# A change to a kernel

A Trainium2 kernel in raw Bass. Each change is traced through the code before it is run; then its result is given, and at the end why.

## The inputs

From the reference program:

~~~python
kernel_name = 'mk_audio_tower_d2_tok_audfeat2048_r4_244dca'
~~~

The reference program's inputs, by name, type and shape:

~~~text
x: float32 [64, 375, 1]
L0_tok_W: float32 [512, 128]
L0_tok_b: float32 [512]
L0_attn_Wq: float32 [512, 512]
L0_attn_Wk: float32 [512, 512]
L0_attn_Wv: float32 [512, 512]
L0_attn_Wp: float32 [512, 512]
L0_ffn_router_w: float32 [512, 16]
L0_ffn_gate_w: float32 [16, 512, 192]
L0_ffn_up_w: float32 [16, 512, 192]
L0_ffn_down_w: float32 [16, 192, 512]
L1_attn_Wq: float32 [512, 512]
L1_attn_Wk: float32 [512, 128]
L1_attn_Wv: float32 [512, 128]
L1_attn_Wo: float32 [512, 512]
L1_ffn_SU_ug: float32 [512]
L1_ffn_SU_dp: float32 [2048]
L1_ffn_Wscale_ug: float32 [4096]
L1_ffn_Wscale_dp: float32 [512]
L1_ffn_W_up: float32 [2048, 512]
L1_ffn_W_gate: float32 [2048, 512]
L1_ffn_W_down: float32 [512, 2048]
~~~

## The kernel

This version passes the check below. Parts that the changes do not touch are left out, as marked.

~~~python
from contextlib import ExitStack
import concourse.bass as bass
from concourse import mybir
F32, F32R, BF16 = mybir.dt.float32, mybir.dt.float32r, mybir.dt.bfloat16
I8, I16 = mybir.dt.int8, mybir.dt.int16
ALU = mybir.AluOpType
ACT = mybir.ActivationFunctionType
AX = mybir.AxisListType.X
P = 128
TILES = 2
TOK = TILES * P
T = 4
C = 512
# ... lines 14 to 26 left out
I = 2048
FC = I // P
# ... lines 29 to 32 left out
K_ID, K_H, K_REP, K_MASK, K_MNEG, K_REV = 0, 128, 256, 768, 832, 896
K_COLS = 912
class Order:
    def __init__(self, eng, sem):
        self.eng, self.sem, self.n, self.of = eng, sem, 0, [0] * TILES
    def mark(self, ins, tile=None):
        ins.then_inc(self.sem, 1)
        self.n += 1
        self.of = [self.n if tile in (None, t) else n for t, n in enumerate(self.of)]
    def settle(self, tile=None):
        self.eng.wait_ge(self.sem, self.n if tile is None else self.of[tile])
def tower(nc, patches, tok_w, tok_b, att_w, router, moe_gu, moe_dn, l1_w, vec_cols, ws_dp, ffn_w,
          down_w, consts, out):
    with ExitStack() as ctx:
        def sb(name, shape, dt=F32, scope=ctx):
            return scope.enter_context(nc.sbuf_tensor(f"s_{name}", shape, dt))
        def sem(name):
            return ctx.enter_context(nc.semaphore(name))
        bank = [ctx.enter_context(nc.psum_tensor(f"bank{i}", [P, 512], F32)) for i in range(8)]
        with ExitStack() as raw_scope:
            ffn_raw = sb("ffn_raw", [P, FC * FCH], F32, raw_scope)
# ... lines 54 to 60 left out
        sb("tail", [P, FC * FCH - MOE_F32])
        big_raw = sb("big_raw", [P, 4 * KC * C])
        with ExitStack() as raw_scope:
            wd_hi = sb("wd_hi", [P, 4, C], F32R, raw_scope)
            wd_lo = sb("wd_lo", [P, 4, C], F32R, raw_scope)
            half_rotated = sb("half_rotated", [P, 4, TOK], F32, raw_scope)
# ... lines 67 to 70 left out
        l1_raw = sb("l1_raw", [P, KC * QKV1 + KC * C])
# ... lines 72 to 77 left out
        con = sb("con", [P, K_REP])
        ident = con[:, K_ID:K_ID + P]
        rev = sb("rev", [P, E])
        xt_hi = sb("xt_hi", [P, KC, TOK], F32R)
        xt_lo = sb("xt_lo", [P, KC, TOK], F32R)
        ident_b = sb("ident_b", [P, P], BF16)
        had = sb("had", [P, P], F32R)
# ... lines 85 to 87 left out
        cols = sb("cols", [P, KC + 3 * FC])
        su_c = cols[:, 0:KC]
        sudp_c, wsu_c, wsg_c = (cols[:, KC + n * FC:KC + (n + 1) * FC] for n in range(3))
# ... lines 91 to 102 left out
        ld_l1, ld_down = sem("ld_l1"), sem("ld_down")
# ... lines 104 to 125 left out
        resth_ready, rest_ready = sem("resth_ready"), sem("rest_ready")
        gate_done, up_done, cb_done = sem("gate_done"), sem("up_done"), sem("cb_done")
        dn_done, fold_done = sem("dn_done"), sem("fold_done")
        silu_done, mul_done, h_raw, h_hi, h_ready = sem("silu_done"), sem("mul_done"), sem("h_raw"), sem("h_hi"), sem("h_ready")
        w1h_ready, w1_ready = sem("w1h_ready"), sem("w1_ready")
        qkv1_done, q1_ready, kv1_ready = sem("qkv1_done"), sem("q1_ready"), sem("kv1_ready")
# ... lines 132 to 145 stand in the diff
        with ExitStack() as s:
            B["gu_hi"] = [sb(f"gu_hi{j}", [P, KC, MAIN], F32R, s) for j in range(2)]
            B["gu_lo"] = [sb(f"gu_lo{j}", [P, KC, MAIN], F32R, s) for j in range(2)]
            B["rest_hi"] = sb("rest_hi", [P, KC, 2, 2, REST // 2], F32R, s)
            B["rest_lo"] = sb("rest_lo", [P, KC, 2, 2, REST // 2], F32R, s)
            with ExitStack() as s2:
                A["patches"] = sb("patches", [P, TOK], F32, s2)
# ... lines 153 to 161 left out
                A["by_pos"] = A["z"][:, 0, 0:TOK]
# ... lines 163 to 175 left out
            with ExitStack() as s2:
                B["dn_hi"] = sb("dn_hi", [P, 3, C], F32R, s2)
                B["dn_lo"] = sb("dn_lo", [P, 3, C], F32R, s2)
                B["silu"] = [sb(f"silu{j}", [P, TOK], F32, s2) for j in range(2)]
                B["hm"] = [sb(f"hm{j}", [P, TOK], F32, s2) for j in range(4)]
                B["sel"] = sb("sel", [P, E, P // 2], F32R, s2)
                B["fold"] = sb("fold", [P, 2, C], F32, s2)
                B["ht_hi"] = [sb(f"ht_hi{j}", [P, 3, TOK], F32R, s2) for j in range(2)]
                B["ht_lo"] = [sb(f"ht_lo{j}", [P, 3, TOK], F32R, s2) for j in range(2)]
                B["top"] = sb("top", [P, 8, TILES, E], F32, s2)
                B["tops"] = sb("tops", [P, 6, TILES], F32, s2)
                B["ct_hi"] = sb("ct_hi", [P, TOK], F32R, s2)
                B["ct_lo"] = sb("ct_lo", [P, TOK], F32R, s2)
        with ExitStack() as s:
# ... lines 190 to 193 left out
            L["kv"] = sb("kv1", [P, TILES, 2 * KV * D], F32, s)
            L["prod"] = sb("prod1", [P, TILES, T, C], F32, s)
            L["sc"] = sb("sc1", [P, 4, TILES, T, H], F32, s)
            L["sh"] = sb("sh1", [P, 3, TILES, H], F32, s)
            M["w_hi"] = [sb(f"f_hi{j}", [P, KC, 2 * P], F32R, s) for j in range(2)]
            M["w_lo"] = [sb(f"f_lo{j}", [P, KC, 2 * P], F32R, s) for j in range(2)]
# ... lines 200 to 209 stand in the diff
                M["xn"] = sb("xn3", [P, TILES, C], F32, s2)
            M["u_lo"] = [sb(f"u_lo{j}", [P, 4, TOK], F32R, s) for j in range(2)]
            M["xf_hi"] = sb("xf_hi", [P, KC, TOK], F32R, s)
            M["xf_lo"] = sb("xf_lo", [P, KC, TOK], F32R, s)
        B["xn"] = prod0[:, 0, 0:TILES, :]
        att_raw = [big_raw[:, m * KC * C:(m + 1) * KC * C].rearrange("p (k n) -> p k n", k=KC) for m in range(4)]
        down_raw = big_raw[:, :].rearrange("p (f n) -> p f n", f=FC)
        qkv1_raw = l1_raw[:, 0:KC * QKV1].rearrange("p (k n) -> p k n", k=KC)
        o1_raw = l1_raw[:, KC * QKV1:].rearrange("p (k n) -> p k n", k=KC)
# ... lines 219 to 245 left out
        def wd_of(f):
# ... lines 247 to 249 left out
            return ((), (4 * q,), (4 * q + 1,), (4 * q + 2,) if f == FC - 1 else (4 * q + 2, 4 * q + 3))[f % 4]
# ... lines 251 to 260 left out
        def tb(t, n):
            return bank[4 * t + n]
# ... lines 263 to 266 left out
        def cb_of(n):
            return (bank[0][:, 0:TOK], bank[0][:, TOK:2 * TOK], bank[4][:, 0:TOK])[n] if n < 3 \
                else up_bank(n)[:, TOK:2 * TOK]
# ... lines 270 to 272 left out
        def _(sp):
            sp.dma_start(bias_row[:], tok_b).then_inc(ld_bias, 16)
            sp.dma_start(A["patches"][:], patches).then_inc(ld_in, 16)
            sp.dma_start(A["tok_w"][:], tok_w).then_inc(ld_tok, 16)
            for m in range(4):
                if m == 2:
                    sp.dma_start(con[:], consts[:, 0:K_REP]).then_inc(ld_con, 16)
                sp.dma_start(big_raw[:, m * KC * C:(m + 1) * KC * C], att_w[m]).then_inc(ld_att[m], 16)
            sp.dma_start(cols[:], vec_cols).then_inc(ld_small, 16)
            sp.dma_start(router_raw[:], router).then_inc(ld_small, 16)
            sp.dma_start(rev[:], consts[:, K_REV:K_REV + E]).then_inc(ld_rev, 16)
            for e in range(2):
                sp.dma_start(moe_gu_raw(e), moe_gu[e]).then_inc(ld_gu[e], 16)
            for n, (ready, moved) in enumerate(((k16_ready, k_swapped), (v16_ready, v_swapped))):
                sp.wait_ge(ready, TILES)
                x, y = A["qkv"][1 + n], A["swapped"][n]
                sp.dma_start(y[0:HALF], x[HALF:P]).then_inc(moved, 16)
                sp.dma_start(y[HALF:P], x[0:HALF]).then_inc(moved, 16)
            sp.dma_start(moe_dn_raw(0), moe_dn[0]).then_inc(ld_dn[0], 16)
            for e in range(2, 4):
# ... lines 293 to 301 stand in the diff
                    sp.wait_ge(rest_ready, p - 1)
                    sp.dma_start(moe_gu_raw(e), moe_gu[e]).then_inc(ld_gu[e % 4], 16)
                sp.wait_ge(dn_ready, p - 1)
                sp.dma_start(moe_dn_raw(p), moe_dn[p]).then_inc(ld_dn[p % 2], 16)
            sp.wait_ge(gu_ready, E)
            sp.wait_ge(rest_ready, PAIRS)
            sp.wait_ge(dn_ready, PAIRS)
            for g in range(4):
                if g == 2:
                    sp.wait_ge(qkv1_done, 2 * TILES)
                sp.dma_start(ffn_raw[:, 4 * g * FCH:4 * (g + 1) * FCH], ffn_w[g]).then_inc(ld_ffn[g], 16)
            by_pos = out.rearrange("t (b s) c -> s (t b) c", s=T)
            for t in range(TILES):
                sp.wait_ge(out_ready, t + 1)
                for j in range(2):
                    sp.dma_start(by_pos[2 * t + j], h[j * HALF:(j + 1) * HALF, t, :]).then_inc(stored, 16)
            sp.wait_ge(stored, 16 * T)
        @block.gpsimd
        def _(pool):
# ... lines 321 to 331 left out
            pool.tensor_copy(had[:], con[:, K_H:K_H + P]).then_inc(con_ready, 1)
# ... lines 333 to 336 left out
            pool.tensor_tensor(rw_lo[:], router_raw[:], rw_hi[:].bitcast(F32), ALU.subtract).then_inc(rw_ready, 1)
# ... lines 338 to 344 left out
            for k in range(KC):
                for n, sign in enumerate((1.0, -1.0)):
                    pool.tensor_scalar(M["hads"][:, n, k, :], con[:, K_H:K_H + P], su_c[:, k:k + 1], sign,
# ... lines 348 to 350 left out
        def _(act):
            junk = Order(act, act_ord)
            def abs_sum(m):
# ... lines 354 to 359 left out
                act.sem_inc(abs_done, 1)
# ... lines 361 to 365 left out
            def exp(n, src, dst):
                act.wait_ge(arg_ready, n + 1)
                act.activation(dst, src, ACT.Exp).then_inc(exp_done, 1)
            def xt_high(n):
                t = n % TILES
# ... lines 371 to 376 stand in the diff
                    act.wait_ge(up_done, unit_of(e - 2) + 1)
                act.copy(B["gu_hi"][e % 2][:], main_of(e)).then_inc(guh_ready, 1)
            def rest_high(e):
                act.wait_ge(ld_gu[e % 4], 16 * (e // 4 + 1))
                if e >= 2:
                    act.wait_ge(up_done, e // 2 * 3)
                act.copy(rest_part("rest_hi", e, 0), rest_of(e, 0))
                act.copy(rest_part("rest_hi", e, 1), rest_of(e, 1)).then_inc(resth_ready, 1)
            act.wait_ge(bias_done, 1)
            act.copy(bias[:], bank[7][:]).then_inc(bias_ready, 1)
# ... lines 387 to 400 left out
            act.copy(A["gx"][:, :, :, 0, :], A["g3"][:, 1:3]).then_inc(gx_ready, 1)
            act.wait_ge(scl_done, 1)
            act.copy(A["gx"][:, :, :, 1, :], bank[1][:, 0:2 * TILES * H].rearrange("p (m a h) -> p m a h", m=2, a=TILES)
# ... lines 404 to 407 left out
            for k in range(KC):
                act.wait_ge(tern_done, k + 1)
                act.copy(A["tern_p"][:, k, :], tern_bank(k)[:]).then_inc(tern_ready, 1)
# ... lines 411 to 413 left out
            act.copy(rw_hi[:], router_raw[:]).then_inc(rw_hi_ready, 1)
            xt_high(0)
            xt_high(1)
            def dn_high(p):
# ... lines 418 to 420 left out
                act.copy(B["dn_hi"][:], moe_dn_raw(p)).then_inc(dnh_ready, 1)
            def gate_silu(n):
# ... lines 423 to 425 left out
                act.activation(B["silu"][n % 2][:], gate_bank(n)[:, 0:TOK], ACT.Silu).then_inc(silu_done, 1)
            def hidden_high(n):
                p, part = n // 3, n % 3
                act.wait_ge(h_raw, n + 1)
                if p >= 2:
                    act.wait_ge(dn_done, p - 1)
                act.copy(B["ht_hi"][p % 2][:, part, :], B["hm"][n % 4][:]).then_inc(h_hi, 1)
            def w1_high(k):
# ... lines 434 to 440 stand in the diff
            exp(1, B["top"][:, 0], B["top"][:, 1])
            gate_silu(0)
            main_high(2)
            gate_silu(1)
            main_high(3)
# ... lines 446 to 449 left out
            act.copy(B["ct_hi"][0:E, :], bank[0][0:E, 0:TOK]).then_inc(cth_ready, 1)
# ... lines 451 to 462 left out
            for p in range(2, PAIRS):
# ... lines 464 to 472 left out
                else:
                    act.wait_ge(w1_ready, KC)
                    i = p - 2 - KC
                    act.copy(half_of(L["o_hi"], i), half_of(o1_raw, i)).then_inc(o1h_ready, 1)
                dn_high(p)
                gate_silu(3 * p + 1)
                if p + 1 < PAIRS:
                    main_high(2 * p + 3)
                hidden_high(3 * p + 1)
# ... lines 482 to 488 stand in the diff
                if f % 4 == 0:
                    act.wait_ge(ld_ffn[f // 4], 16)
                if f >= 2:
                    act.wait_ge(fu_done, f - 1)
                act.copy(M["w_hi"][f % 2][:], ffn_chunk_raw(f)).then_inc(fwh_ready, 1)
            def kv_out(t):
                act.wait_ge(qkv1_done, 2 * t + 1)
                act.copy(L["kv"][:, t, :], tb(t, 3)[:, 0:2 * KV * D]).then_inc(kv1_ready, 1)
            def q_out(t):
                act.wait_ge(qkv1_done, 2 * t + 2)
                act.activation(L["q"][:, t, :], tb(t, 2)[:], ACT.Copy, scale=float(D) ** -0.5).then_inc(q1_ready, 1)
            kv_out(0)
            f_high(0)
            q_out(0)
# ... lines 503 to 522 stand in the diff
            def u_high(g):
                if g >= 2:
                    act.wait_ge(down_done, 4 * (g - 1))
                for i in range(2):
                    act.wait_ge(u_raw, 2 * g + i + 1)
                    act.copy(half_of(M["u_hi"][g % 2], i), half_of(M["u"], i)).then_inc(u_hi, 1)
            for f in range(FC):
                j = f % 2
                act.wait_ge(fg_done, f + 1)
                act.activation(M["silu"][j][:], tb(j, 0)[:, 0:TOK], ACT.Silu, scale=wsg_c[:, f:f + 1]
                               ).then_inc(fsilu, 1)
                if f + 2 < FC:
# ... lines 535 to 551 stand in the diff
            for c in range(FC - 3, FC):
                wd_high(c)
        @block.tensor
        def _(pe):
            def transposes(n, src, t):
                pe.wait_ge(xn_ready, n + 1 if n < 6 else n - 1)
                for k in range(KC):
                    last = pe.transpose(tb(t, XT_BANK[n // 2])[:, k * P:(k + 1) * P], src[:, t, k * P:(k + 1) * P], ident)
                last.then_inc(xnt_done, 1)
            def split_products(dst, x, w_hi, w_lo, first=True, last=True):
                x_hi, x_lo = x
                pe.matmul(dst, x_hi, w_hi, start=first, stop=False)
                pe.matmul(dst, x_hi, w_lo, start=False, stop=False)
                return pe.matmul(dst, x_lo, w_hi, start=False, stop=last)
            def high_products(dst, t, w_hi, w_lo):
                for k in range(KC):
                    pe.matmul(dst, xt(k, t)[0], w_hi(k), start=(k == 0), stop=False)
                    pe.matmul(dst, xt(k, t)[0], w_lo(k), start=False, stop=False)
            def low_products(dst, t, w_hi):
                for k in range(KC):
                    last = pe.matmul(dst, xt(k, t)[1], w_hi(k), start=False, stop=(k == KC - 1))
# ... lines 573 to 575 left out
            def warm_up(n, spare_bank, count):
                pe.wait_ge(pe_wake, n)
                keep_warm(spare_bank, count)
            def keep_warm(spare_bank, count):
                for _ in range(count):
                    pe.matmul(spare_bank[:, 0:TOK].rearrange("p (i n) -> p i n", i=2), had[:],
                              had[:].unsqueeze(1).to_broadcast([P, 2, P]), start=True, stop=True)
            def early_warm(count, spare_bank=bank[6]):
# ... lines 584 to 589 stand in the diff
            pe.matmul(bank[7][:], onesf[0:1, :], bias_row[:], start=True, stop=True).then_inc(bias_done, 1)
            early_warm(2)
            pe.wait_ge(ld_tok, 16)
            pe.wait_ge(by_pos_ready, 1)
            for t in range(TILES):
                pe.matmul(tb(t, 0)[:], A["by_pos"][:, t * P:(t + 1) * P], A["tok_w"][:], start=True, stop=True
                          ).then_inc(emb_done, 1)
            def weight_total(m, dst):
                pe.wait_ge(abs_done, m + 1)
                pe.matmul(dst, onesf[:], A["asum"][:, m:m + 1], start=True, stop=True).then_inc(tot_done, 1)
            def project(m, n, t):
                pe.wait_ge(side_done, 2 * m + n + 1)
                for k in range(KC):
                    last = pe.matmul(tb(t, (0, 2, 3)[m])[:], A["qxt"][:, t, k, :], side_of(m, n)[:, k, :],
# ... lines 604 to 606 left out
            def quantised_transposes(t):
                pe.wait_ge(qx_ready, t + 1)
                ps = tb(t, 1)[:].bitcast(BF16)
# ... lines 610 to 651 left out
            warm_up(1, bank[1], WARM[0])
            for t in range(TILES):
                for c in range(2):
                    pe.wait_ge(val0_ready, 2 * t + c + 1)
                    for a in range(TILES):
                        last = pe.matmul(tb(t, 3)[:], ident, prod0[:, t, 2 * a + c, :], start=(c + a == 0), stop=(c + a == 2))
                last.then_inc(sum0_done, 1)
            pe.wait_ge(tern_ready, KC)
            for t in range(TILES):
                transposes(t, A["xn"], t)
                keep_warm(bank[3], FILL)
                pe.wait_ge(xt_hi_ready, t + 1)
                for k in range(KC):
                    pe.matmul(tb(t, 0)[:], xt(k, t)[0], A["tern_p"][:, k, :], start=(k == 0), stop=False)
                pe.wait_ge(xt_ready, t + 1)
                low_products(tb(t, 0)[:], t, lambda k: A["tern_p"][:, k, :]).then_inc(proj_done, 1)
                if t == 0:
                    keep_warm(bank[3], 3)
            def router_high(t):
# ... lines 671 to 679 stand in the diff
            router_high(0)
            keep_warm(bank[3], 6)
            pe.wait_ge(xt_ready, 3)
            router_low(0)
            keep_warm(bank[3], 4)
            transposes(3, B["xn"], 1)
            keep_warm(bank[3], 5)
# ... lines 687 to 700 left out
            def unit(n, with_combine=True):
# ... lines 702 to 711 left out
                if n == 0:
                    def first_products(i, x, first, last):
                        for up, done in ((0, gate_done), (1, up_done)):
                            for k in range(KC):
                                ins = pe.matmul((up_bank if up else gate_bank)(n)[:, 0:TOK],
# ... lines 717 to 728 left out
                for up, done in ((0, gate_done), (1, up_done)):
                    dst = (up_bank if up else gate_bank)(n)[:, 0:TOK]
                    for k in range(KC):
                        w_hi, w_lo = half_weights(n, k, up)
                        pe.matmul(dst, w_hi, xt_hi[:, k, :], start=(k == 0), stop=False)
                        pe.matmul(dst, w_hi, xt_lo[:, k, :], start=False, stop=False)
                        last = pe.matmul(dst, w_lo, xt_hi[:, k, :], start=False, stop=(k == KC - 1))
# ... lines 736 to 738 left out
            def dn_part(p, n, t):
                x = (B["ht_hi"][p % 2][:, n, t * P:(t + 1) * P], B["ht_lo"][p % 2][:, n, t * P:(t + 1) * P])
                return split_products(tb(t, 0)[:], x, B["dn_hi"][:, n, :], B["dn_lo"][:, n, :],
                                      p == 0 and n == 0, p == PAIRS - 1 and n == 2)
            def dn(p):
# ... lines 744 to 747 left out
                    order = ((0, 0), (1, 0), (0, 1), (2, 0), (1, 1), (2, 1))
                for n, t in order:
                    if t == 0:
                        pe.wait_ge(h_ready, 3 * p + n + 1)
                    last = dn_part(p, n, t)
                    if p == PAIRS - 1 and (n, t) == (2, 0):
# ... lines 754 to 759 stand in the diff
                last = pe.transpose(bank[0][0:E, t * P:(t + 1) * P], B["top"][:, 7, t, :], ident)
            last.then_inc(combt_done, 1)
            unit(3, False)
            pe.wait_ge(sel_ready, 1)
            pe.wait_ge(ct_ready, 1)
# ... lines 765 to 767 left out
            dn(0)
            unit(5)
            for p in range(2, PAIRS):
                unit(3 * p)
                dn(p - 1)
# ... lines 773 to 785 stand in the diff
                    pe.wait_ge(xt_ready, 5 + t)
                    low_products(dst, t, lambda k: w1_hi[:, k, a:b]).then_inc(qkv1_done, 1)
                pe.wait_ge(kv1_ready, t + 1)
                pe.matmul(tb(t, 0)[:, 0:2 * KV * D], swap_f[:], L["kv"][:, t, :], start=True, stop=True
                          ).then_inc(swap1_done, 1)
            def values(t):
                keys = 2 + t
                pe.wait_ge(q1_ready, t + 1)
                for s in range(keys):
                    pe.wait_ge(val_ready, 2 * t + s + 1)
                    for k in range(KC):
                        last = pe.matmul(tb(t, 2)[:, k * P:(k + 1) * P], L["prod"][:, t, s, k * P:(k + 1) * P], ident,
# ... lines 798 to 814 stand in the diff
                    for k in range(KC):
                        sign = bin(i & k).count("1") % 2
                        last = pe.matmul(dst[:, i % 2 * TOK:(i % 2 + 1) * TOK], M["hads"][:, sign, k, :], x[:, k, :],
                                         start=(first and i % 2 == 0 and k == 0),
                                         stop=(not first and i % 2 == 1 and k == KC - 1))
# ... lines 820 to 825 left out
            half_transform(1, xt_hi, True)
            half_transform(1, xt_lo, False).then_inc(xf_done, 1)
            def ffn_gu(f):
                j = f % 2
                pe.wait_ge(fw_ready, f + 1)
# ... lines 831 to 836 stand in the diff
                                  start=(w == "w_hi" and k == 0), stop=False)
                if f == 0:
                    for part in range(2):
                        pe.wait_ge(xfh_ready, part + 1)
                        for n in range(2):
# ... lines 842 to 846 left out
                            by_high(n, k)
                for n, done in ((0, fg_done), (1, fu_done)):
                    for k in range(KC):
                        if f == 0 and n == 0 and k % 2 == 0:
                            pe.wait_ge(xf_ready, k // 2 + 1)
# ... lines 852 to 864 stand in the diff
            def down(c):
                pe.wait_ge(wd_ready, c + 1)
                pe.wait_ge(u_ready, u_count(c))
                for t in range(TILES):
                    last = down_tile(c, t)
# ... lines 870 to 880 stand in the diff
                for c in range(FC - 4, FC):
                    if t == 0:
                        pe.wait_ge(wd_ready, c + 1)
                        pe.wait_ge(u_ready, u_count(c))
                    last = down_tile(c, t)
                last.then_inc(down_done, 1)
        @block.vector
        def _(dve):
            o = Order(dve, dve_ord)
            def moments(t):
# ... lines 891 to 895 left out
                dve.tensor_scalar(vare[:, t:t + 1], mv[:, t, 1:2], LN_EPS, None, ALU.add).then_inc(var_ready, 1)
            def normalised(n, t, xn):
                dve.wait_ge(rstd_ready, TILES * n + t + 1)
                return dve.tensor_scalar(xn[:, t, :], h[:, t, :], mv[:, t, 0:1], rstd[:, t:t + 1],
                                         ALU.subtract, ALU.mult)
            def rounded(dst, src):
                return dve.tensor_scalar(dst, src, MAGIC, -MAGIC, ALU.add, ALU.add)
            def xt_low(n):
                t = n % TILES
                dve.wait_ge(xt_hi_ready, n + 1)
                dve.tensor_tensor(xt_lo[:, :, t * P:(t + 1) * P],
                                  tb(t, XT_BANK[n // 2])[:].rearrange("p (k n) -> p k n", k=KC),
                                  xt_hi[:, :, t * P:(t + 1) * P].bitcast(F32), ALU.subtract).then_inc(xt_ready, 1)
# ... lines 909 to 923 left out
            def embedded(t):
                dve.wait_ge(emb_done, t + 1)
                o.mark(dve.tensor_tensor(h[:, t, :], tb(t, 0)[:], bias[:], ALU.add), t)
# ... lines 927 to 933 left out
            def token_round(t):
                o.settle(t)
                o.mark(dve.tensor_scalar(z[:, t, :], A["xn"][:, t, :], am[:, 2, t:t + 1], MAGIC, ALU.mult, ALU.add), t)
                o.settle(t)
                dve.tensor_scalar(A["qx"][:, t, :], z[:, t, :], -MAGIC, None, ALU.add).then_inc(qx_ready, 1)
            def transposed_out(t):
                dve.wait_ge(qxt_done, t + 1)
                dve.tensor_copy(A["qxt"][:, t, :, :], tb(t, 1)[:].bitcast(BF16)[:, 0:C].rearrange("p (k n) -> p k n", k=KC)
# ... lines 942 to 958 left out
            def largest(m, t):
                dve.wait_ge(qkv0_done, 2 * m + t + 1)
                o.mark(dve.tensor_reduce(am3[:, m, t, :], heads(tb(t, (0, 2, 3)[m])[:]), AX, ALU.max,
# ... lines 962 to 979 left out
            def head_round(m, done):
                for t in range(TILES):
                    dve.tensor_tensor(heads(A["qkv"][m][:, t, :]), heads(tb(t, (0, 2, 3)[m])[:]), over_d(f3[:, m, t, :]),
# ... lines 983 to 1015 left out
            def softmax_arg(sc, sh):
# ... lines 1017 to 1019 left out
                dve.tensor_tensor(sc[:, 2], sc[:, 1], over_s(sh[:, 0]), ALU.subtract).then_inc(arg_ready, 1)
                dve.sem_inc(pe_wake, 1)
# ... lines 1022 to 1025 left out
            dve.tensor_tensor(fold16, two[:, :, 0:D // 2], two[:, :, D // 2:D], ALU.add).then_inc(qk_done, 1)
            dve.wait_ge(qk_done, 3)
            o.mark(dve.tensor_reduce(sc[:, 0].rearrange("p t s h -> p (t s h)"), fold16, AX, ALU.add))
# ... lines 1029 to 1037 left out
            o.mark(dve.tensor_reduce(sh[:, 1], over_keys(sc[:, 3]), AX, ALU.add))
            o.mark(dve.tensor_scalar(sc[:, 1], sc[:, 3], 127.0, MAGIC, ALU.mult, ALU.add))
            o.settle()
            o.mark(dve.tensor_scalar(sh[:, 2], sh[:, 1], 127.0, None, ALU.mult))
            o.mark(dve.scalar_tensor_tensor(sc[:, 0], sc[:, 1], -MAGIC, gx(1), ALU.add, ALU.mult))
# ... lines 1043 to 1056 left out
            for t in range(TILES):
                a, a8, summed = am3[:, :, t], k16, heads(tb(t, 3)[:])
                if t == 0:
                    dve.wait_ge(guh_ready, 1)
                low = dve.tensor_tensor(half_of(B["gu_lo"][0], t), half_of(main_of(0), t), half_of(B["gu_hi"][0], t).bitcast(F32),
                                        ALU.subtract)
# ... lines 1063 to 1078 left out
            for t in range(TILES):
                m = am[:, :, t:t + 1]
                dve.wait_ge(proj_done, t + 1)
                o.mark(dve.tensor_reduce(m[:, 0], tb(t, 0)[:], AX, ALU.max, apply_absolute_value=True), t)
# ... lines 1083 to 1093 left out
                o.mark(dve.tensor_scalar(q16[:, t, :], tb(t, 0)[:], m[:, 2], None, ALU.mult), t)
                o.settle(t)
                dve.scalar_tensor_tensor(h[:, t, :], q16[:, t, :], m[:, 3], h[:, t, :], ALU.mult, ALU.add
# ... lines 1097 to 1101 left out
            def main_low(e):
                dve.wait_ge(guh_ready, e + 1)
                dve.tensor_tensor(B["gu_lo"][e % 2][:], main_of(e), B["gu_hi"][e % 2][:].bitcast(F32), ALU.subtract
                                  ).then_inc(gu_ready, 1)
            def rest_low(p):
                dve.wait_ge(resth_ready, 2 * p + 2)
                for j in range(2):
                    for up in range(2):
                        last = dve.tensor_tensor(rest_part("rest_lo", 2 * p + j, up), rest_of(2 * p + j, up),
                                                 rest_part("rest_hi", 2 * p + j, up).bitcast(F32), ALU.subtract)
                last.then_inc(rest_ready, 1)
            def dn_low(p):
                dve.wait_ge(dnh_ready, p + 1)
                dve.tensor_tensor(B["dn_lo"][:], moe_dn_raw(p), B["dn_hi"][:].bitcast(F32), ALU.subtract
# ... lines 1116 to 1128 left out
            dve.tensor_tensor(top[:, 0], scores, over_e(tops[:, 0, :]), ALU.subtract).then_inc(arg_ready, 1)
# ... lines 1130 to 1143 left out
            o.mark(dve.scalar_tensor_tensor(top[:, 6], top[:, 4], -2.0, prob, ALU.mult, ALU.add))
            o.settle()
            pick(top[:, 6], 1)
            o.mark(dve.tensor_tensor(tops[:, 4, :], tops[:, 1, :], tops[:, 2, :], ALU.add))
            o.mark(dve.tensor_tensor(top[:, 5], top[:, 4], top[:, 5], ALU.add))
# ... lines 1149 to 1153 left out
            def gate_up(n):
# ... lines 1155 to 1160 left out
                dve.tensor_tensor(B["hm"][n % 4][:], up_bank(n)[:, 0:TOK], B["silu"][n % 2][:], ALU.mult
# ... lines 1162 to 1167 left out
            def hidden_low(n):
                p, part = n // 3, n % 3
                dve.wait_ge(h_hi, n + 1)
                dve.tensor_tensor(B["ht_lo"][p % 2][:, part, :], B["hm"][n % 4][:],
                                  B["ht_hi"][p % 2][:, part, :].bitcast(F32), ALU.subtract).then_inc(h_ready, 1)
            def w1_low(k):
                dve.wait_ge(w1h_ready, k + 1)
                dve.tensor_tensor(w1_lo[:, k, :], qkv1_raw[:, k, :], w1_hi[:, k, :].bitcast(F32), ALU.subtract
                                  ).then_inc(w1_ready, 1)
            fold = B["fold"][:]
            def fold_of(g):
                return (down_raw[:, 2 * (g // 4) + 4 * i:2 * (g // 4) + 4 * i + 2, :] for i in range(4))
            def fold_even(g):
# ... lines 1181 to 1186 stand in the diff
            def fold_odd(g):
                s0, s1, s2, s3 = fold_of(g)
                o.settle()
                o.mark(dve.tensor_tensor(s0, s1, s3, ALU.add))
                o.mark(dve.tensor_tensor(s3, s1, s3, ALU.subtract))
            def fold_sums(g):
                s0, s1, s2, s3 = fold_of(g)
                o.settle()
                o.mark(dve.tensor_tensor(s1, fold, s0, ALU.subtract))
                o.mark(dve.tensor_tensor(s0, fold, s0, ALU.add))
            def fold_rest(g):
# ... lines 1198 to 1200 left out
                o.mark(dve.tensor_tensor(spare, s2, s3, ALU.add))
                o.mark(dve.tensor_tensor(s3, s2, s3, ALU.subtract))
# ... lines 1203 to 1213 left out
            dve.tensor_tensor(B["ct_lo"][0:E, :], bank[0][0:E, 0:TOK], B["ct_hi"][0:E, :].bitcast(F32), ALU.subtract
# ... lines 1215 to 1233 left out
            for p in range(2, PAIRS):
# ... lines 1235 to 1244 left out
                else:
                    i = p - 2 - KC
                    dve.wait_ge(o1h_ready, i + 1)
                    dve.tensor_tensor(half_of(L["o_lo"], i), half_of(o1_raw, i), half_of(L["o_hi"], i).bitcast(F32),
                                      ALU.subtract).then_inc(o1_ready, 1)
                dn_low(p)
                gate_up(3 * p + 1)
                weighted(3 * p + 1)
                if p + 1 < PAIRS:
                    main_low(2 * p + 3)
                hidden_low(3 * p + 1)
# ... lines 1256 to 1261 stand in the diff
                    dve.sem_inc(pe_wake, 1)
                else:
                    dve.wait_ge(dn_done, PAIRS)
                o.mark(dve.tensor_tensor(h[:, t, :], tb(t, 0)[:], h[:, t, :], ALU.add), t)
                if t == 1:
                    normalised(2, 0, L["xn"]).then_inc(xn_ready, 1)
# ... lines 1268 to 1271 left out
            def f_low(f):
                dve.wait_ge(fwh_ready, f + 1)
                dve.tensor_tensor(M["w_lo"][f % 2][:], ffn_chunk_raw(f), M["w_hi"][f % 2][:].bitcast(F32), ALU.subtract
# ... lines 1275 to 1278 left out
            def keys_of(t, s, part):
                kv = tb(s // 2, 0) if s % 2 else L["kv"][:, s // 2]
# ... lines 1281 to 1291 left out
            def weights(t):
                n = 2 * t + 2
                o.settle(t)
                o.mark(dve.tensor_reduce(sc[:, 0, t, 0:n], prod[:, t, 0:n].rearrange("p s (h d) -> p s h d", h=H), AX, ALU.add), t)
                o.settle(t)
                own = sc[:, 0, t, n - 1, :]
                o.mark(dve.tensor_scalar(own, own, seen01[:, 0:1], seen01[:, 1:2], ALU.mult, ALU.add), t)
# ... lines 1299 to 1305 left out
                dve.tensor_tensor(sc[:, 2, t, 0:n], sc[:, 0, t, 0:n], over_n(sh[:, 0, t]), ALU.subtract).then_inc(arg_ready, 1)
                dve.sem_inc(pe_wake, 1)
                dve.wait_ge(exp_done, 3 + t)
                o.mark(dve.tensor_reduce(sh[:, 1, t], by_head(3), AX, ALU.add), t)
# ... lines 1310 to 1314 left out
            def weighted_values(t):
# ... lines 1316 to 1322 left out
                if t == 1:
                    o.settle(t)
                    dve.tensor_tensor(prod[:, t, 2, :], prod[:, t, 2, :], prod[:, t, 3, :], ALU.add).then_inc(val_ready, 1)
# ... lines 1326 to 1333 left out
            def added(t):
                dve.wait_ge(proj_done, 3 + t)
                o.mark(dve.tensor_tensor(h[:, t, :], tb(t, 3)[:], h[:, t, :], ALU.add), t)
# ... lines 1337 to 1341 left out
            f_low(1)
            added(1)
            moments(1)
            dve.wait_ge(ld_small, 48)
            o.mark(dve.scalar_tensor_tensor(wsu_c, wsu_c, float(I) ** -0.5, sudp_c, ALU.mult, ALU.mult))
# ... lines 1347 to 1352 stand in the diff
            for n in range(2):
                dve.wait_ge(xfh_ready, n + 1)
                dve.scalar_tensor_tensor(M["xf_lo"][:, 2 * n:2 * n + 2, :], tb(n, 2)[:].rearrange("p (k n) -> p k n", k=2),
# ... lines 1356 to 1366 stand in the diff
                if g >= 1:
                    dve.wait_ge(u_ready, 2 * g)
                for i, op in enumerate((ALU.add, ALU.subtract)):
                    dve.tensor_tensor(half_of(M["u"], i), every_other(half_rotated, 0), every_other(half_rotated, 1),
                                      op).then_inc(u_raw, 1)
            def u_low(g):
                for i in range(2):
                    dve.wait_ge(u_hi, 2 * g + i + 1)
                    dve.tensor_tensor(half_of(M["u_lo"][g % 2], i), half_of(M["u"], i),
                                      half_of(M["u_hi"][g % 2], i).bitcast(F32), ALU.subtract).then_inc(u_ready, 1)
            def wd_low(c):
                dve.wait_ge(wdh_ready, c + 1)
                dve.tensor_tensor(wd_lo[:, c % 4, :], down_raw[:, c, :], wd_hi[:, c % 4, :].bitcast(F32),
                                  ALU.subtract).then_inc(wd_ready, 1)
            o.settle()
            for f in range(FC):
# ... lines 1383 to 1395 stand in the diff
                    wd_low(c)
            within_pairs(FC // 4 - 1)
            wd_low(FC - 5)
            across_pairs(FC // 4 - 1)
            wd_low(FC - 4)
            u_low(FC // 4 - 1)
            for c in range(FC - 3, FC):
                wd_low(c)
            for t in range(TILES):
                dve.wait_ge(down_done, FC - 4 + t + 1)
                y = M["u"][:, 2 * t:2 * t + 2, :].rearrange("p a n -> p (a n)")
                o.mark(dve.tensor_tensor(y, tb(t, 2)[:], wsdp[:], ALU.mult), t)
                o.settle(t)
                dve.tensor_tensor(h[:, t, :], y, h[:, t, :], ALU.add).then_inc(out_ready, 1)
            dve.wait_ge(out_ready, TILES)
def _tables(np):
    i = np.arange(P)
    con = np.zeros((P, K_COLS), np.float32)
    con[:, K_ID:K_ID + P] = np.eye(P)
    bits = np.array([[bin(a & b).count("1") for b in range(P)] for a in range(P)])
    con[:, K_H:K_H + P] = 1 - 2 * (bits % 2)
    for s in range(T):
        con[:, K_REP + s * P:K_REP + (s + 1) * P] = (i[:, None] // T == i[None, :] // T) & (i[:, None] % T == s)
        seen = (s <= i % T)[:, None].astype(np.float32)
        con[:, K_MASK + s * H:K_MASK + (s + 1) * H] = seen
        con[:, K_MNEG + s * H:K_MNEG + (s + 1) * H] = np.where(seen > 0, 0.0, -FMAX)
    con[:, K_REV:K_REV + E] = E - np.arange(E)
    return con
def kernel(**inputs):
# ... lines 1425 to 1433 left out
    arrays = {
        "patches": np.stack([x[:, P // 2 * n:P // 2 * n + P] for n in range(T)], 1).reshape(TOK, P).T,
# ... lines 1436 to 1450 left out
    arrays["l1_w"] = np.concatenate([chunked(qkv).reshape(P, -1), chunked(a["L1_attn_Wo"]).reshape(P, -1)], 1)
# ... lines 1452 to 1455 left out
    gate, up = (chunked(a[f"L1_ffn_{n}"].T).reshape(P, KC, FC, P) for n in ("W_gate", "W_up"))
    arrays["ffn_w"] = np.stack([gate, up], 3).reshape(P, KC, 4, FC // 4, 2 * P).transpose(2, 0, 3, 1, 4).reshape(4, P, -1)
# ... lines 1458 to 1466 left out
    return r.results[0]["out"].reshape(TOK // T, T, C)
~~~

## The check

Each version is built for the chip and then run in the instruction-level simulator with its race detector on. The run must end, and the outputs must be finite and agree with the reference within bounds. A version can fail by a data race, a semaphore race, a deadlock, NaN or inf, wrong values, a read of memory that it has not written, or a refusal by the build. The simulator fills memory that was never written with NaN and refuses most reads of bytes that still belong to an earlier tile. The race detector takes semaphore waits and drains, with what follows from them, as order. Queue order serves between TensorE's matmuls and transposes, except in the row-tile case below; on another engine it does not order a compute instruction's write after an earlier compute instruction's read, whatever the distance. It also counts as data races, when nothing orders them, two engines on one PSUM bank and 32-partition quadrant, reads included; two matmuls from different row tiles of one tiling mode into one bank and quadrant; and two Pool instructions in which different Q7 cores both read or both write the same 16 partitions, the cores being counted from each operand's start partition. A wait on an engine's compute instruction covers its earlier compute instructions. Most reads of SBUF or PSUM bytes last written under another tensor's name are refused, padding included.

## Change 1, to the kernel above

~~~diff
--- before.py
+++ after.py
@@ -132,14 +132,17 @@
         swap1_done, val_ready = sem("swap1_done"), sem("val_ready")
         hads_ready, xf_done, xfh_ready, xf_ready = sem("hads_ready"), sem("xf_done"), sem("xfh_ready"), sem("xf_ready")
         fwh_ready, fw_ready, fg_done, fu_done = sem("fwh_ready"), sem("fw_ready"), sem("fg_done"), sem("fu_done")
-        fsilu, fglu, fh_hi, fh_ready = sem("fsilu"), sem("fglu"), sem("fh_hi"), sem("fh_ready")
-        hd_done, hd_copied, hd_read = sem("hd_done"), sem("hd_copied"), sem("hd_read")
+        fsilu, fglu = sem("fsilu"), sem("fglu")
+        turn_done, turned, hd_read = sem("turn_done"), sem("turned"), sem("hd_read")
         u_raw, u_hi, u_ready, wdh_ready, wd_ready, down_done = sem("u_raw"), sem("u_hi"), sem("u_ready"), sem("wdh_ready"), sem("wd_ready"), sem("down_done")
         moe_done = sem("moe_done")
         out_ready, pe_wake = sem("out_ready"), sem("pe_wake")
         h_ready0, rw_hi_ready = sem("h_ready0"), sem("rw_hi_ready")
         o1h_ready, o1_ready = sem("o1h_ready"), sem("o1_ready")
         XT_BANK = (1, 2, 1, 2, 1)
+        TURNS = (0, 4, 8, 12, 1, 5, 9, 13, 2, 6, 3, 7, 10, 14, 11, 15)
+        TURN_BANK = (7, 3, 7, 7, 7, 6, 2, 7, 1, 1, 5, 1, 0, 4, 0, 4)
+        TURNS_FIRST = 4
         WARM, GAP, FILL = (18, 24), 20, 7
         UP_HALF = 0.5 + 2.0 ** -24
         A, B, L, M = {}, {}, {}, {}
@@ -200,10 +203,7 @@
             M["hads"] = sb("hads", [P, 2, KC, P], F32R, s)
         with ExitStack() as s:
             M["silu"] = [sb(f"fs{j}", [P, TOK], F32, s) for j in range(2)]
-            M["h"] = [sb(f"fh{j}", [P, TOK], F32, s) for j in range(2)]
-            M["h_hi"] = [sb(f"fhh{j}", [P, TOK], F32R, s) for j in range(4)]
-            M["h_lo"] = [sb(f"fhl{j}", [P, TOK], F32R, s) for j in range(4)]
-            M["a"] = sb("fa", [P, 2, TOK], F32, s)
+            M["h"] = [sb(f"fh{j}", [P, 4, TOK], F32, s) for j in range(2)]
             M["u"] = sb("u", [P, 4, TOK], F32, s)
             M["u_hi"] = [sb(f"u_hi{j}", [P, 4, TOK], F32R, s) for j in range(2)]
             with ExitStack() as s2:
@@ -293,9 +293,9 @@
                 sp.dma_start(moe_gu_raw(e), moe_gu[e]).then_inc(ld_gu[e], 16)
             sp.dma_start(moe_dn_raw(1), moe_dn[1]).then_inc(ld_dn[1], 16)
             sp.dma_start(wsdp[:], ws_dp.to_broadcast([P, C])).then_inc(ld_small, 16)
-            sp.dma_start(l1_raw[:], l1_w).then_inc(ld_l1, 16)
             sp.wait_ge(side_done, 8)
             sp.dma_start(big_raw[:], down_w).then_inc(ld_down, 16)
+            sp.dma_start(l1_raw[:], l1_w).then_inc(ld_l1, 16)
             for p in range(2, PAIRS):
                 for e in (2 * p, 2 * p + 1):
                     sp.wait_ge(gu_ready, e - 3)
@@ -371,6 +371,9 @@
                 act.wait_ge(xnt_done, n + 1)
                 act.copy(xt_hi[:, :, t * P:(t + 1) * P], tb(t, XT_BANK[n // 2])[:].rearrange("p (k n) -> p k n", k=KC)
                          ).then_inc(xt_hi_ready, 1)
+            def turned_back(i):
+                act.wait_ge(turn_done, i + 1)
+                act.copy(down_raw[:, TURNS[i], :], bank[TURN_BANK[i]][:]).then_inc(turned, 1)
             def main_high(e):
                 act.wait_ge(ld_gu[e % 4], 16 * (e // 4 + 1))
                 if e >= 2:
@@ -434,7 +437,10 @@
                 if k == 0:
                     act.wait_ge(ld_l1, 16)
                 act.copy(w1_hi[:, k, :], qkv1_raw[:, k, :]).then_inc(w1h_ready, 1)
+            for i in range(3):
+                turned_back(i)
             xt_high(2)
+            turned_back(3)
             xt_high(3)
             act.wait_ge(h_ready0, 2)
             act.copy(B["sel"][:], ident[:, 0:E].unsqueeze(2).to_broadcast([P, E, P // 2])).then_inc(sel_ready, 1)
@@ -482,7 +488,11 @@
                 gate_silu(3 * p + 2)
             hidden_high(UNITS - 1)
             act.activation(spare1[:], neg_half[:], ACT.Exp)
+            turned_back(4)
+            turned_back(5)
             xt_high(4)
+            turned_back(6)
+            turned_back(7)
             xt_high(5)
             act.wait_ge(dn_done, PAIRS)
             def f_high(f):
@@ -503,20 +513,27 @@
             kv_out(1)
             exp(2, L["sc"][:, 2, 0, 0:2], L["sc"][:, 3, 0, 0:2])
             q_out(1)
+            turned_back(8)
             f_high(1)
             xt_high(6)
             exp(3, L["sc"][:, 2, 1, 0:4], L["sc"][:, 3, 1, 0:4])
+            turned_back(9)
+            turned_back(10)
+            turned_back(11)
             act.activation(spare1[:], neg_half[:], ACT.Silu)
             xt_high(7)
             xt_high(8)
+            for i in range(12, 15):
+                turned_back(i)
             xt_high(9)
+            turned_back(15)
             for n in range(2):
                 act.wait_ge(xf_done, n + 1)
                 act.activation(M["xf_hi"][:, 2 * n:2 * n + 2, :], tb(n, 2)[:].rearrange("p (k n) -> p k n", k=2),
                                ACT.Copy, scale=float(C) ** -0.5).then_inc(xfh_ready, 1)
             def wd_high(c):
                 if c == 0:
-                    act.wait_ge(fold_done, 1)
+                    act.wait_ge(fold_done, 2)
                 if c >= 4:
                     act.wait_ge(down_done, c - 3)
                 act.copy(wd_hi[:, c % 4, :], down_raw[:, c, :]).then_inc(wdh_ready, 1)
@@ -535,17 +552,8 @@
                     f_high(f + 2)
                 if f >= 4 and f % 4 == 2:
                     u_high(f // 4 - 1)
-                act.wait_ge(fglu, f + 1)
-                if f >= 4:
-                    act.wait_ge(hd_done, f - 3)
-                act.copy(M["h_hi"][f % 4][:], M["h"][j][:]).then_inc(fh_hi, 1)
                 for c in wd_of(f):
                     wd_high(c)
-                if f % 4 == 3:
-                    act.wait_ge(hd_done, f)
-                    if f >= 4:
-                        act.wait_ge(hd_read, f // 4)
-                    act.copy(M["a"][:], tb(0, 3)[:].rearrange("p (i n) -> p i n", i=2)).then_inc(hd_copied, 1)
             wd_high(FC - 5)
             wd_high(FC - 4)
             u_high(FC // 4 - 1)
@@ -584,6 +592,16 @@
                 ones_b = onesf[:].bitcast(BF16)
                 for _ in range(count):
                     pe.matmul(spare_bank[:, 0:TOK], ones_b[:, 0:P], ones_b[:, 0:TOK], start=True, stop=True)
+            def turn(i):
+                if i == 0:
+                    pe.wait_ge(ld_down, 16)
+                if i == TURNS_FIRST:
+                    pe.wait_ge(fold_done, 1)
+                earlier = [k for k in range(i) if TURN_BANK[k] == TURN_BANK[i]]
+                if earlier:
+                    pe.wait_ge(turned, earlier[-1] + 1)
+                pe.matmul(bank[TURN_BANK[i]][:], con[:, K_H:K_H + P], down_raw[:, TURNS[i], :], start=True, stop=True
+                          ).then_inc(turn_done, 1)
             pe.wait_ge(con_ready, 1)
             early_warm(5)
             pe.wait_ge(ld_bias, 16)
@@ -671,9 +689,11 @@
                 high_products(bank[4][:, t * E:(t + 1) * E], t, lambda k: rw_hi[:, k, :], lambda k: rw_lo[:, k, :])
             def router_low(t):
                 return low_products(bank[4][:, t * E:(t + 1) * E], t, lambda k: rw_hi[:, k, :])
-            keep_warm(bank[3], 12)
+            for i in range(3):
+                turn(i)
             transposes(2, B["xn"], 0)
-            keep_warm(bank[3], 10)
+            turn(3)
+            keep_warm(bank[3], 2)
             pe.wait_ge(rw_ready, 1)
             pe.wait_ge(h_ready0, TILES)
             pe.wait_ge(xt_hi_ready, 3)
@@ -754,6 +774,8 @@
                         last.then_inc(moe_done, 1)
                 last.then_inc(dn_done, 1)
             for n in range(3):
+                if n == 2:
+                    pe.wait_ge(turned, TURNS_FIRST)
                 unit(n, False)
             pe.wait_ge(comb_ready, 1)
             for t in range(TILES):
@@ -773,13 +795,17 @@
                 unit(3 * p + 1)
                 unit(3 * p + 2)
             dn(PAIRS - 1)
-            warm_up(2, bank[3], WARM[1])
+            turn(4)
+            turn(5)
             transposes(4, L["xn"], 0)
-            keep_warm(bank[3], 5)
+            turn(6)
+            turn(7)
             pe.wait_ge(w1_ready, KC)
             for t in range(TILES):
                 for dst, a, b in ((tb(t, 3)[:, 0:QKV1 - C], C, QKV1), (tb(t, 2)[:], 0, C)):
                     pe.wait_ge(xt_hi_ready, 5 + t)
+                    if a == 0 or t == 1:
+                        pe.wait_ge(turned, 7 + t)
                     high_products(dst, t, lambda k: w1_hi[:, k, a:b], lambda k: w1_lo[:, k, a:b])
                     if (t, a) == (0, C):
                         transposes(5, L["xn"], 1)
@@ -798,17 +824,20 @@
                                          start=(s == 0 and k == 0), stop=(s == keys - 1 and k == KC - 1))
                 last.then_inc(xnt_done, 1)
             for t in range(TILES):
-                warm_up(3 + t, bank[1], 3 + 5 * t)
+                for i in ((8,), (9, 10, 11))[t]:
+                    turn(i)
                 values(t)
                 pe.wait_ge(o1_ready, 2)
                 pe.wait_ge(xt_hi_ready, 7 + t)
                 high_products(tb(t, 3)[:], t, lambda k: L["o_hi"][:, k, :], lambda k: L["o_lo"][:, k, :])
                 pe.wait_ge(xt_ready, 7 + t)
                 low_products(tb(t, 3)[:], t, lambda k: L["o_hi"][:, k, :]).then_inc(proj_done, 1)
+            pe.wait_ge(turned, 12)
             transposes(8, M["xn"], 0)
-            keep_warm(bank[0], GAP)
+            for i in range(12, 15):
+                turn(i)
             transposes(9, M["xn"], 1)
-            keep_warm(bank[0], FILL)
+            turn(15)
             def half_transform(j, x, first):
                 dst = tb(j, 2)
                 for i in (2 * j, 2 * j + 1):
@@ -831,6 +860,8 @@
                 if f >= 2:
                     pe.wait_ge(fsilu, f - 1)
                     pe.wait_ge(fglu, f - 1)
+                else:
+                    pe.wait_ge(turned, FC - 1 + f)
                 def by_high(n, k):
                     for w in ("w_hi", "w_lo"):
                         pe.matmul(tb(j, n)[:, 0:TOK], M[w][j][:, k, n * P:(n + 1) * P], M["xf_hi"][:, k, :],
@@ -852,13 +883,6 @@
                         last = pe.matmul(tb(j, n)[:, 0:TOK], M["w_hi"][j][:, k, n * P:(n + 1) * P], M["xf_lo"][:, k, :],
                                          start=False, stop=(k == KC - 1))
                     last.then_inc(done, 1)
-            def rotate(f):
-                pe.wait_ge(fh_ready, f + 1)
-                if f >= 4 and f % 4 < 2:
-                    pe.wait_ge(hd_read if f % 2 else hd_copied, f // 4)
-                dst = tb(f % 2, 3)[:, f % 4 // 2 * TOK:(f % 4 // 2 + 1) * TOK]
-                pe.matmul(dst, had[:], M["h_hi"][f % 4][:], start=True, stop=False)
-                pe.matmul(dst, had[:], M["h_lo"][f % 4][:], start=False, stop=True).then_inc(hd_done, 1)
             def down_tile(c, t):
                 x = tuple(M[n][c // 4 % 2][:, c % 4, t * P:(t + 1) * P] for n in ("u_hi", "u_lo"))
                 return split_products(tb(t, 2)[:], x, wd_hi[:, c % 4, :], wd_lo[:, c % 4, :], c == 0, c == FC - 1)
@@ -870,11 +894,8 @@
                 last.then_inc(down_done, 1)
             for f in range(FC):
                 ffn_gu(f)
-                if f >= 1:
-                    rotate(f - 1)
                 if f >= 7:
                     down(f - 7)
-            rotate(FC - 1)
             for c in range(9, FC - 4):
                 down(c)
             for t in range(TILES):
@@ -1181,6 +1202,7 @@
                 s0, s1, s2, s3 = fold_of(g)
                 if g == 0:
                     dve.wait_ge(ld_down, 16)
+                    dve.wait_ge(turned, TURNS_FIRST)
                 o.settle()
                 o.mark(dve.tensor_tensor(fold, s0, s2, ALU.add))
                 o.mark(dve.tensor_tensor(s2, s0, s2, ALU.subtract))
@@ -1256,6 +1278,8 @@
                 gate_up(3 * p + 2)
                 weighted(3 * p + 2)
             hidden_low(UNITS - 1)
+            o.settle()
+            dve.sem_inc(fold_done, 1)
             for t in range(TILES):
                 if t == 0:
                     dve.wait_ge(moe_done, 1)
@@ -1347,6 +1371,7 @@
             xt_low(8)
             normalised(3, 1, M["xn"]).then_inc(xn_ready, 1)
             xt_low(9)
+            dve.wait_ge(turned, FC)
             fold_piece(PAIRS - 1)
             o.settle()
             dve.sem_inc(fold_done, 1)
@@ -1356,11 +1381,10 @@
                                          float(C) ** -0.5, M["xf_hi"][:, 2 * n:2 * n + 2, :].bitcast(F32),
                                          ALU.mult, ALU.subtract).then_inc(xf_ready, 1)
             def within_pairs(g):
-                dve.wait_ge(hd_copied, g + 1)
-                dve.wait_ge(hd_done, 4 * g + 4)
-                odd = tb(1, 3)[:].rearrange("p (i n) -> p i n", i=2)
-                o.mark(dve.tensor_tensor(half_rotated[:, 0:2], M["a"][:], odd, ALU.add))
-                dve.tensor_tensor(half_rotated[:, 2:4], M["a"][:], odd, ALU.subtract).then_inc(hd_read, 1)
+                dve.wait_ge(fglu, 4 * g + 4)
+                even, odd = M["h"][g % 2][:, 0:4:2, :], M["h"][g % 2][:, 1:4:2, :]
+                o.mark(dve.tensor_tensor(half_rotated[:, 0:2], even, odd, ALU.add))
+                dve.tensor_tensor(half_rotated[:, 2:4], even, odd, ALU.subtract).then_inc(hd_read, 1)
             def across_pairs(g):
                 o.settle()
                 dve.wait_ge(hd_read, g + 1)
@@ -1383,13 +1407,12 @@
                 j = f % 2
                 dve.wait_ge(fsilu, f + 1)
                 dve.wait_ge(fu_done, f + 1)
-                dve.scalar_tensor_tensor(M["h"][j][:], tb(j, 1)[:, 0:TOK], wsu_c[:, f:f + 1], M["silu"][j][:],
+                if f >= 8:
+                    dve.wait_ge(hd_read, f // 4 - 1)
+                dve.scalar_tensor_tensor(M["h"][f // 4 % 2][:, f % 4, :], tb(j, 1)[:, 0:TOK], wsu_c[:, f:f + 1], M["silu"][j][:],
                                          ALU.mult, ALU.mult).then_inc(fglu, 1)
                 if f + 2 < FC:
                     f_low(f + 2)
-                dve.wait_ge(fh_hi, f + 1)
-                dve.tensor_tensor(M["h_lo"][f % 4][:], M["h"][j][:], M["h_hi"][f % 4][:].bitcast(F32), ALU.subtract
-                                  ).then_inc(fh_ready, 1)
                 if f >= 4 and f % 4 < 3:
                     (within_pairs, across_pairs, u_low)[f % 4](f // 4 - 1)
                 for c in wd_of(f):
~~~

### Trace

1. Hunks in order.
- Semaphores: fh_hi, fh_ready, hd_done, hd_copied go; turn_done, turned come, with TURNS, TURN_BANK, TURNS_FIRST = 4.
- SBUF: M["h"] becomes 2 x [P,4,TOK]; M["h_hi"], M["h_lo"], M["a"] go, so M["u"] and everything after it shifts.
- SP: the l1_raw load moves behind down_w.
- ACT: turned_back(i) copies a bank into down_raw, at sixteen places; wd_high(0) waits fold_done 2; the h_hi and a copies go.
- PE: turn(i) replaces many warm matmuls; turned waits are added in unit 2, the qkv loop, before transposes(8), and in ffn_gu; rotate goes.
- DVE: fold_even(0) waits turned 4; fold_done is raised twice; turned 16 is awaited before the last fold piece; within_pairs reads M["h"]; the product goes to slot f%4.

2. Algebra. The old path made H·h per 128-chunk, then mixed four chunks, then multiplied by the folded down weights. The new path multiplies down chunks by H instead. con's H block is symmetric, so matmul(con_H, down chunk) gives H·W, and h^T(HW) = (Hh)^T W. The scale is the same ±1 matrix. The even/odd views `M["h"][g % 2][:, 0:4:2, :]` and `1:4:2` are chunks 0,2 and 1,3, as banks 3 and 7 held them. Equal.

3. Does folding mix a turned with an unturned chunk? fold_of uses chunks {0,1},{4,5},{8,9},{12,13} for the first half, elementwise, so {0,4,8,12} mix only together. TURNS starts 0,4,8,12, all turned before fold_even(0) by `dve.wait_ge(turned, TURNS_FIRST)`. {1,5,9,13} are turned after fold_done 1. The last piece, by its index fold_rest of the second half, reads s2, s3 = chunks 10,11,14,15, and waits for turned 16. The same H on every chunk commutes with the elementwise fold, provided no live intermediate sits in `fold` at fold_done 1. Lines 1203 to 1244, which place the pieces, are left out, but eight pieces with only PAIRS-1 after the loop fit.

4. Operands of turn: con and down_raw are both F32, the output is [P,512] fp32, one full bank. The stationary is con[:,128:256], inside K_REP = 256 columns, loaded before con_ready 6. down_raw is awaited by ld_down 16. Legal.

5. Banks of turns 0 to 3: 7,3,7,7. Turn 2 waits turned 1, turn 3 waits turned 3. Then keep_warm(bank[3]) follows turned 3, so ACT's read of bank 3 (turned 2) is over. Bank 7 last held the t=1 sum, whose reader precedes xn_ready for transposes(1). Unit 2 waits turned 4. The bank functions are left out; unit 0's full inputs also follow xt_high(3), which ACT issues after turned_back(3).

6. Turns 4 to 7: banks 7,6,2,7. Unit banks were read before h_ready 24, which dn(7) awaited. Turn 4 waits fold_done 1, raised after o.settle(), so DVE's fold accesses are complete. Turn 7 waits turned 5. Product into bank 2 (a == 0, t=0) waits turned 7, covering turn 6. t=1 waits turned 8, covering banks 7 and 6. Bank 3 at t=0 had its last turn at index 1. Right counts.

7. Turns 8 to 11: banks 1,1,5,1. Banks 1 and 5 held transposes 4 and 5; xt_ready 5 and 6 were awaited by low_products. Turn 9 waits turned 9, turn 11 waits turned 10. transposes(8), (9) into banks 1, 5 follow turned 12. Turns 12 to 15: banks 0,4,0,4, with waits 13 and 14. Swapped keys in banks 0 and 4 are read by DVE for values; the last val_ready comes after o.settle(t), and values(1) awaits count 5. Free. ffn_gu(0) writes banks 0,1 after turned 15; ffn_gu(1) writes 4,5 after turned 16.

8. Can ACT and PE wait on each other? ACT order: 0,1,2, xt2, 3, xt3; PE order: turns 0,1,2, transposes 2, turn 3. Turn 3 needs turned 3, given before xt2. Middle: ACT 4,5,xt4,6,7,xt5; PE 4,5,T4,6,7, then products needing xt_hi 5, then T5. Turn 4 needs DVE's inc, which sits before DVE's moe_done wait. Later: turned_back(8) after q_out(1), and PE reaches turn(8) after kv1_ready 2, which ACT gave earlier. Turn 9 needs turned 9 only. turned_back(9) stands behind exp(3), fed by DVE weights(1), not by PE's turns. The end: turned_back(12..14), xt9, 15; PE 12,13,14,T9,15. DVE waits turned 16 after xt_low(9). No cycle.

9. Do removed waits leave silu[j] open? ACT writes silu for f after fg_done f+1; PE's ffn_gu(f) waited fglu f-1, so DVE has read the f-2 copy. Closed through PE. M["h"] slot reuse at f=8 waits hd_read 1, raised by within_pairs(0) at f=4; f=12 waits 2, raised at f=8. hd_read is on the subtract, and covers the earlier add.

10. half_rotated overwritten after across_pairs read it, same engine? within_pairs(g) waits fglu 4g+4, the product of f=4g+3, issued after across_pairs(g-1) at f=4g+1. A wait on it covers earlier instructions. Closed for g=1,2,3.

11. fold_done: ACT's wd_high(0) now asks 2, the two sem_incs give 2. ld_small totals 48 still. pe_wake increments without waiters are harmless. The l1 load only arrives later, w1_high waits ld_l1.

12. Layout. The last arena was 2+2+4+4+2 = 14 KiB before M["u"]; it is now 2+8 = 10. So M["xn"] moves from byte offset 26 KiB to 22 KiB, over a different part of the L arena. Its tile 0 is written by normalised(3,0), evidently in lines 1337 to 1341, before added(1), while PE may read the o weights. The w_hi buffers in the L arena must lie past the old 42 KiB end; with prod 16 KiB behind kv, the moved xn would fall on kv or on what lines 190 to 193 allocate. kv and q are finished by then; o_hi there would be a race, yet those are filled while B["gu_hi"] at the arena base is live, so that placement is unlikely. The deciding lines are left out. The total shrinks, so space is no matter.

13. Weighing: counts, banks and algebra close. Riskiest new access is turn/turned_back rewriting down_raw between fold pieces, closed by `pe.wait_ge(fold_done, 1)` and `dve.wait_ge(turned, FC)`. The residual doubt is a data race from the shifted M["xn"]. The forecast is a pass.

Verdict before the run: it passes the check (chance of passing: 73 in 100).

### Result

The version passed the check. It also gave the right result on a Trainium2 chip.

## Why change 1 passed

A near version failed with a data race:

~~~text
PsumBankConflict: PSUM bank conflict (core 0): PE WRITE(bank3) and the earlier Activation READ(bank3) both use PSUM bank 3, partitions 0-31, and nothing orders them: the earlier instruction is Activation instruction #32 and engine PE is only synchronized with Activation instructions through #31.
Prior Instruction I-262 : ACT TensorCopy wait:S[turn_done]>=3 out=[dt.float32@s_big_raw_set+4096:[[8192, 128], [1, 512]]] in=[dt.float32@bank3_set:[[512, 128], [1, 512]]]  update:S[turned]++1
[cut]
~~~

From that version to this one:

~~~diff
--- before.py
+++ after.py
@@ -142,5 +142,5 @@
         XT_BANK = (1, 2, 1, 2, 1)
         TURNS = (0, 4, 8, 12, 1, 5, 9, 13, 2, 6, 3, 7, 10, 14, 11, 15)
-        TURN_BANK = (3, 7, 3, 7, 7, 6, 2, 7, 1, 1, 5, 1, 0, 4, 0, 4)
+        TURN_BANK = (7, 3, 7, 7, 7, 6, 2, 7, 1, 1, 5, 1, 0, 4, 0, 4)
         TURNS_FIRST = 4
         WARM, GAP, FILL = (18, 24), 20, 7
~~~

The tightest place is `keep_warm(bank[3], 2)`, issued right after `turn(3)`. It writes bank 3, which ACT reads in `turned_back`, and it carries no wait of its own. The only order comes from `pe.wait_ge(turned, earlier[-1] + 1)` inside `turn`.

With `TURN_BANK` starting (7, 3, 7, 7), turn 3 finds `earlier` = [0, 2] and waits for turned 3. Bank 3 was used by turn 1 alone, whose ACT read raises turned to 2, so that read is over.

In the near version, starting (3, 7, 3, 7), turn 2 used bank 3 and its ACT read raises turned to 3. Turn 3 had `earlier` = [1] and waited only for turned 2. `pe.wait_ge(xt_hi_ready, 3)` comes after the warm matmuls. The message matches: the ACT copy waits `turn_done` >= 3 and reads bank 3 as instruction #32, while PE is synchronised only through #31. That the PE write is the warm matmul is likely; the message does not print it.

The rule is that two engines on one PSUM bank and quadrant need an order, reads included. The task's check states it, and the Trainium skill's PSUM page makes it a hardware error. The later turns hold by the waits for turned 7 and 8, 12, and 15 and 16.

The trace in hindsight. The forecast was right. Step 5 decided it: turn 3 waits for turned 3, and the bank 3 read is turned 2, which is exactly what the near version lacked. Step 1 is false in "at sixteen places": there are sixteen calls from twelve places, two of them loops. The other bank, semaphore and byte counts recount correctly. Steps 3 and 12 rested on left-out lines, the placing of the fold pieces and the arena of `M["xn"]`; step 5 also left the bank functions unseen. The pass settles the doubt of step 12 about a race from the shifted `M["xn"]`, and the chip's right result agrees.

To carry over. When a PSUM bank is handed between a matmul and another engine's copy under one counting semaphore, check each unguarded filler matmul: unless something else orders it after that read, such as a wait on a later compute instruction of the reading engine, the last count its engine waited for must reach the last read of that very bank, so recompute it whenever the bank table changes.
